# A change to a kernel

A Trainium2 kernel in raw Bass. Each change is traced through the code before it is run; then its result is given, and at the end why.

## The inputs

The reference program's inputs, by name, type and shape:

~~~text
x: float32 [32, 32, 256]
cond_2048: float32 [32, 256]
L0_cond_W_ih: float32 [256, 768]
L0_cond_W_hh: float32 [256, 768]
L0_cond_b_ih: float32 [768]
L0_cond_b_hh: float32 [768]
L0_ffn_w_router: float32 [256, 128]
L0_ffn_w_gate: float32 [256, 1024]
L0_ffn_w_up: float32 [256, 1024]
L0_ffn_w_down: float32 [128, 256]
L0_ffn_amplitudes: float32 [128, 8, 2]
L0_ffn_expert_scale: float32 [128]
L0_ffn_shared_w_gate: float32 [256, 256]
L0_ffn_shared_w_up: float32 [256, 256]
L0_ffn_shared_w_down: float32 [256, 256]
~~~

## The kernel

This version passes the check below. Parts that the changes do not touch are left out, as marked.

~~~python
from contextlib import ExitStack
import concourse.bass as bass
from concourse import mybir
F32 = mybir.dt.float32
F32R = mybir.dt.float32r
BF16 = mybir.dt.bfloat16
ALU = mybir.AluOpType
ACT = mybir.ActivationFunctionType
B, T, D = 32, 32, 256
P = 128
Q = 32
NJ = P // Q
FJ = D // NJ
KB = D // P
TC = P // B
NC = T // TC
E, K, I = 128, 8, 128
TOPK, EPS = 4, 1e-8
UW = 256
NU = K * I // UW + 1
NB = 3
LOWEST, HIGHEST = -3.0e38, 3.0e38
HN, R, Z, IN = 0, FJ, 2 * FJ, 3 * FJ
WARM = 10
SKEW = 2
EARLY = [4, 5, 6, 7, 10, 11, 14, 15, 18, 19, 22, 23, 26, 27, 30, 31]
EARLY_PAIRS = [[0], [1], [2], [3], [4, 5], [6, 7]]
TURN_PAIR = {0: 2, 2: 4, 3: 6}
KEEP_PAIR_SCALAR = {0: 2}
KEEP_PAIR_VECTOR = {2: 4, 3: 6}
HI_AT = [(0, 0), (0, 0), (0, 2), (2, 4), (4, 6), (6, 8), (8, 10)]
LO_VECTOR_AT = [[], [], [], [2], [4], [5], [8]]
LO_POOL_AT = [[], [], [0], [1], [3], [6], [7], [9]]
NE = len(EARLY)
def build(nc, x, cond, w_ih, w_hh, b_ih, b_hh, w_router, w_gate, w_up, w_down, amplitudes, expert_scale,
          sw_gate, sw_up, sw_down, out):
    with ExitStack() as ctx:
        def sb(name, shape, dt=F32):
            return ctx.enter_context(nc.sbuf_tensor(name, shape, dt))
        def bank(name):
            return ctx.enter_context(nc.psum_tensor(name, [P, 512], F32))
        def sem(name):
            return ctx.enter_context(nc.semaphore(name))
# ... lines 44 to 46 left out
        whi = sb("whi", [P, KB, 2, UW * NU], F32R)
        wlo = sb("wlo", [P, KB, 2, UW * NU], F32R)
        rraw = sb("rraw", [P, KB, E])
        wrouter = sb("wrouter", [P, KB, 2, E], F32R)
        draw = sb("draw", [P, 3, D])
        dhi_w = sb("dhi_w", [P, 3, D], F32R)
        dlo_w = sb("dlo_w", [P, 3, D], F32R)
# ... lines 54 to 73 left out
        hThi = sb("hThi", [P, 3, KB, B, TC], F32R)
        hTlo = sb("hTlo", [P, 3, KB, B, TC], F32R)
# ... lines 76 to 81 left out
        sc_out = sb("sc_out", [P, FJ, 2])
        th = sb("th", [P, 2, UW])
        p1 = sb("p1", [P, 2, UW])
        q = sb("q", [P, 2, K * I])
        shared = sb("shared", [P, 2, 2 * I])
        lx = sb("lx", [P, E + TOPK])
        v8 = sb("v8", [P, 8])
        keys = sb("keys", [P, 8])
        negmax = sb("negmax", [P, 1])
        ex = sb("ex", [P, E])
        exsum = sb("exsum", [P, 1])
        marked = sb("marked", [P, E + TOPK])
        em = sb("em", [P, E])
        sum4 = sb("sum4", [P, 1])
        den = sb("den", [P, 1])
        rec = sb("rec", [P, 1])
        emT = sb("emT", [P, P])
        coef = sb("coef", [P, 2, K])
        qc = sb("qc", [P, K * I])
        half = sb("half", [P, 4 * I])
        quarter = sb("quarter", [P, 2 * I])
        mixed = sb("mixed", [P, I])
        dhi = sb("dhi", [P, 2, 3, P], F32R)
        dlo = sb("dlo", [P, 2, 3, P], F32R)
        ot = sb("ot", [P, 2, D])
        gates = [bank("gates0"), bank("gates1")]
        unit_bank = [bank(f"unit{n}") for n in range(NB)]
        route = bank("route")
        turned = bank("turned")
        down = bank("down")
        LOGITS, EMT, COEF = slice(0, 2 * E), slice(2 * E, 3 * E), slice(3 * E, 3 * E + K)
        last_turned, last_down = gates[1], gates[0]
        early_bank = unit_bank + [turned, down]
        scaled_up = qc[:, 0:2 * UW].rearrange("p (n c) -> p n c", n=2)
        ld_bias = sem("ld_bias")
        ld_wih = [sem(f"ld_wih{s}") for s in range(KB)]
        ld_whh = sem("ld_whh")
        ld_h0 = sem("ld_h0")
        ld_x_first = sem("ld_x_first")
        ld_x = [sem(f"ld_x{pair}") for pair in range(NC // 2)]
        ld_mix = sem("ld_mix")
        ld_routed = [sem(f"ld_routed{pair}") for pair in range(2)]
        ld_shared = sem("ld_shared")
# ... lines 125 to 156 left out
        hTlo_ready = sem("hTlo_ready")
        logits_ready = sem("logits_ready")
        unit_ready = sem("unit_ready")
        th_ready = sem("th_ready")
        p1_ready = sem("p1_ready")
        q_ready = sem("q_ready")
        topk_step = sem("topk_step")
        ex_ready = sem("ex_ready")
        emT_turned = sem("emT_turned")
        emT_ready = sem("emT_ready")
        coef_psum = sem("coef_psum")
        coef_ready = sem("coef_ready")
        pool_mix = sem("pool_mix")
        turned_ready = sem("turned_ready")
        up_scaled = sem("up_scaled")
        dhi_ready = sem("dhi_ready")
        dlo_ready = sem("dlo_ready")
        dlo_last = sem("dlo_last")
        down_ready = sem("down_ready")
        out_ready = sem("out_ready")
        stored = [sem("stored0"), sem("stored1")]
        TOPK_STEPS = 7
        MIX_STEPS = 5
        PIECES = [(u, s) for u in range(NU) for s in range(KB)]
        LO_VECTOR = sum(LO_VECTOR_AT, [])
        LO_POOL = sum(LO_POOL_AT, [])
        LAST = NC - 1
        block = ctx.enter_context(nc.Block())
        def pairs(w):
            return w.rearrange("(p s) n -> p s n", s=KB)
        def natural(tile, columns):
            return tile[:, columns].rearrange("p (c s) -> p c s", s=KB)
        def by_block(tile, a):
            return tile[:, :, a].rearrange("p (s c) -> p c s", s=KB)
        def unit_order(p):
            return list(range(NU)) if p < NC - 1 else [NU - 1] + list(range(NU - 1))
        def load_x(queue, c0, c1):
            for c in range(c0, c1):
                queue.dma_start(xtok[:, c, :], x.rearrange("b (c t) d -> b c t d", t=TC)[:, c]).then_inc(ld_x[c // 2] if c else ld_x_first, 16)
        def x_block(t, s):
            return xT[:, t // TC, s, B * (t % TC):B * (t % TC + 1)]
        @block.sync
        def _(sp):
            load_x(sp, 0, 1)
            for s in range(KB):
                sp.dma_start(wih[:, s, :], pairs(w_ih)[:, s, :]).then_inc(ld_wih[s], 16)
            sp.dma_start(whh[:, :, 0:D], pairs(w_hh)[:, :, 2 * D:3 * D]).then_inc(ld_whh, 16)
            sp.dma_start(whh[:, :, D:3 * D], pairs(w_hh)[:, :, 0:2 * D]).then_inc(ld_whh, 16)
            sp.wait_ge(ld_wih[0], 16)
            load_x(sp, 2, NC)
            sp.dma_start(rraw[:, :, :], pairs(w_router)).then_inc(ld_router, 16)
            for pair in range(2):
                cols = slice(2 * UW * pair, 2 * UW * (pair + 1))
                for a, w in enumerate((w_gate, w_up)):
                    sp.dma_start(wraw[:, :, a, cols], pairs(w)[:, :, cols])\
                        .then_inc(ld_routed[pair], 16)
            for a, w in enumerate((sw_gate, sw_up)):
                sp.dma_start(wraw[:, :, a, K * I:K * I + 2 * I], pairs(w))\
                    .then_inc(ld_shared, 16)
            sp.dma_start(amp[:, :, :], amplitudes).then_inc(ld_mix, 16)
            sp.dma_start(scale_e[:, :], expert_scale.rearrange("(e o) -> e o", o=1)).then_inc(ld_mix, 16)
            sp.dma_start(draw[:, 0, :], w_down).then_inc(ld_down, 16)
            sp.dma_start(draw[:, 1:3, :], sw_down.rearrange("(s p) n -> p s n", p=P)).then_inc(ld_down, 16)
            def store(p):
                sp.wait_ge(out_ready, p + 1)
                sp.dma_start(out.rearrange("b (c t) d -> c b t d", t=TC)[p], ot[:, p % 2, :])\
                    .then_inc(stored[p % 2], 16)
            for p in range(NC):
                store(p)
            for parity in range(2):
                sp.wait_ge(stored[parity], 16 * (NC // 2))
        @block.gpsimd
        def _(pool):
# ... lines 230 to 238 left out
            def halves(t):
                c, k = t // TC, t % TC
                pool.wait_ge(hT_ready, t + 2)
                if k == 0 and c >= 3:
                    pool.wait_ge(unit_ready, NU * (c - 2))
                pool.tensor_copy(hThi[:, c % 3, :, :, k], hT[:, c % 2, :, k, :]).then_inc(hThi_ready, 1)
                pool.wait_ge(hThi_ready, t + 1)
                pool.tensor_tensor(hTlo[:, c % 3, :, :, k], hT[:, c % 2, :, k, :],
                                   hThi[:, c % 3, :, :, k].bitcast(F32), ALU.subtract).then_inc(hTlo_ready, 1)
            def scale_basis(p, part):
                if part == 0:
                    pool.wait_ge(coef_ready, p + 1)
                pool.wait_ge(q_ready, NU * p + 2 * (part + 1))
                ks, cols = slice(K // 2 * part, K // 2 * (part + 1)), slice(K // 2 * I * part, K // 2 * I * (part + 1))
                pool.tensor_tensor(qc[:, cols].rearrange("p (k i) -> p k i", i=I),
                                   q[:, p % 2, cols].rearrange("p (k i) -> p k i", i=I),
                                   coef[:, p % 2, ks].rearrange("p (k o) -> p k o", o=1).to_broadcast([P, K // 2, I]),
                                   ALU.mult).then_inc(pool_mix, 1)
            def add_basis(p):
                pool.wait_ge(pool_mix, MIX_STEPS * p + 2)
                pool.tensor_tensor(half[:, :], qc[:, 0:4 * I], qc[:, 4 * I:8 * I], ALU.add).then_inc(pool_mix, 1)
                pool.wait_ge(pool_mix, MIX_STEPS * p + 3)
                pool.tensor_tensor(quarter[:, :], half[:, 0:2 * I], half[:, 2 * I:4 * I], ALU.add)\
                    .then_inc(pool_mix, 1)
                pool.wait_ge(pool_mix, MIX_STEPS * p + 4)
                if p >= 1:
                    pool.wait_ge(turned_ready, p)
                pool.tensor_tensor(mixed[:, :], quarter[:, 0:I], quarter[:, I:2 * I], ALU.add)\
                    .then_inc(pool_mix, 1)
            def lo_piece(i):
                u, s = PIECES[i]
                cols = slice(UW * u, UW * (u + 1))
                pool.wait_ge(w_hi, i + 2)
                for a in range(2):
                    last = pool.tensor_tensor(wlo[:, s, a, cols], wraw[:, s, a, cols], whi[:, s, a, cols].bitcast(F32),
                                              ALU.subtract)
                last.then_inc(w_lo_pool, 1)
            def lo_down():
                pool.wait_ge(w_hi, len(PIECES) + 2)
                for a in range(3):
                    last = pool.tensor_tensor(dlo_w[:, a, :], draw[:, a, :], dhi_w[:, a, :].bitcast(F32), ALU.subtract)
                last.then_inc(w_lo_pool, 1)
            def mixing(f):
                p, k = f // TC, f % TC
                if p >= 0 and k == 3:
                    scale_basis(p, 0)
                if p >= 1 and k == 0:
                    scale_basis(p - 1, 1)
                    add_basis(p - 1)
# ... lines 288 to 301 left out
            scaled = q[:, LAST % 2, :]
            pool.wait_ge(q_ready, NU * LAST + 3)
            pool.tensor_tensor(half[:, 0:2 * I], scaled[:, 0:2 * I], scaled[:, 2 * I:4 * I], ALU.add)\
                .then_inc(tail_mix, 1)
            pool.wait_ge(tail_mix, 1)
            pool.wait_ge(q_ready, NU * LAST + 4)
            pool.tensor_tensor(quarter[:, :], half[:, 0:2 * I], scaled[:, 4 * I:6 * I], ALU.add).then_inc(tail_mix, 1)
        @block.scalar
        def _(act):
            for name, dst in ((b_ih, bi4), (b_hh, bh4)):
                act.dma_start(dst[:, :, :], name.rearrange("(g j c) -> j g c", g=3, j=NJ)).then_inc(ld_bias, 16)
            for j in range(NJ):
                act.dma_start(h0[Q * j:Q * (j + 1), :], cond[:, FJ * j:FJ * (j + 1)]).then_inc(ld_h0, 16)
            load_x(act, 1, 2)
            def keep_bias():
                act.wait_ge(bias_raised, 1)
                act.activation(bias[:, :], down[:, 0:4 * FJ], ACT.Copy).then_inc(bias_ready, 1)
            def load_gates(t):
                if t == 2:
                    act.wait_ge(bias_ready, 1)
                if t == EARLY[0]:
                    act.wait_ge(early_hn, 1)
                if t in EARLY:
                    act.wait_ge(early_ready, EARLY.index(t) // 2 + 1)
                act.activation(gates[t % 2][:, 0:4 * FJ], early[:, EARLY.index(t), :] if t in EARLY else bias[:, :],
                               ACT.Copy).then_inc(gates_loaded, 1)
            def keep_x_pair(c):
                act.wait_ge(x_raised, c + 2)
                act.activation(xT[:, c:c + 2, :, :].rearrange("p c s (t b) -> p (c s) t b", t=TC),
                               route[:, 0:4 * P].rearrange("p (a b t) -> p a t b", a=2 * KB, t=TC), ACT.Copy)\
                    .then_inc(x_pair_turned, 1)
            def tanh_rz(t):
                act.wait_ge(gates_ready, t + 1)
                act.activation(trz[:, :], gates[t % 2][:, R:R + 2 * FJ], ACT.Tanh, scale=0.5).then_inc(rz_ready, 1)
                act.wait_ge(rz_ready, t + 1)
                act.activation(by_block(sc_mul, 1), natural(trz, slice(FJ, 2 * FJ)), ACT.Copy, bias=0.5, scale=-0.5)\
                    .then_inc(omz_ready, 1)
            def tanh_n(t):
                act.wait_ge(pre_ready, t + 1)
                act.activation(by_block(sc_add, 0), natural(pre, slice(0, FJ)), ACT.Tanh).then_inc(n_ready, 1)
            def hi_router():
                act.wait_ge(ld_router, 16)
                act.activation(wrouter[:, :, 0, :], rraw[:, :, :], ACT.Copy).then_inc(w_hi, 1)
            def hi_pieces(first, end):
                for u, s in PIECES[first:end]:
                    cols = slice(UW * u, UW * (u + 1))
                    act.wait_ge(ld_routed[u // 2] if u < NU - 1 else ld_shared, 16 * 2)
                    act.activation(whi[:, s, :, cols], wraw[:, s, :, cols], ACT.Copy).then_inc(w_hi, 1)
            def hi_down():
                act.wait_ge(ld_down, 32)
                act.activation(dhi_w[:, :, :], draw[:, :, :], ACT.Copy).then_inc(w_hi, 1)
            def tanh_gate(n):
                act.wait_ge(unit_ready, n + 1)
                if n >= 2:
                    act.wait_ge(p1_ready, n - 1)
                act.activation(th[:, n % 2, :], unit_bank[n % NB][:, 0:UW], ACT.Tanh, scale=0.5)\
                    .then_inc(th_ready, 1)
            def softmax_exp(p):
                act.wait_ge(topk_step, TOPK_STEPS * p + 3)
                act.activation(ex[:, :], lx[:, 0:E], ACT.Exp, bias=negmax[:, :], accum_out=exsum[:, :])\
                    .then_inc(ex_ready, 1)
            def copy_emT(p):
                act.wait_ge(emT_turned, p + 1)
                act.activation(emT[:, :], route[:, EMT], ACT.Copy).then_inc(emT_ready, 1)
            def scale_up(u):
                n = NU * LAST + 1 + u
                act.wait_ge(unit_ready, n + 1)
                if u == 0:
                    act.wait_ge(coef_ready, NC)
                    act.wait_ge(pool_mix, MIX_STEPS * (LAST - 1) + 3)
                if u >= 2:
                    act.wait_ge(q_ready, n - 1)
                for k in range(2):
                    last = act.activation(scaled_up[:, u % 2, I * k:I * (k + 1)],
                                          unit_bank[n % NB][:, UW + I * k:UW + I * (k + 1)], ACT.Copy,
                                          scale=coef[:, LAST % 2, 2 * u + k:2 * u + k + 1])
                last.then_inc(up_scaled, 1)
            def hi_turned(p, source, parts, step):
                act.wait_ge(turned_ready, step)
                if p >= 2:
                    act.wait_ge(down_ready, p - 1)
                act.activation(dhi[:, p % 2, parts, :], source[:, 0:3 * P].rearrange("p (a b) -> p a b", a=3)[:, parts],
                               ACT.Copy).then_inc(dhi_ready, 1)
            def prepare(t):
                if t + 2 < T:
                    load_gates(t + 2)
                if t == 1:
                    hi_router()
                if t in KEEP_PAIR_SCALAR:
                    keep_x_pair(KEEP_PAIR_SCALAR[t])
                if t < len(HI_AT):
                    hi_pieces(*HI_AT[t])
            def slot(f):
                p, k = f // TC, f % TC
                if p < 0:
                    return
                if k == 0:
                    if p >= 1:
                        tanh_gate(NU * p - 1)
                elif k == 1:
                    softmax_exp(p)
                    tanh_gate(NU * p)
                elif k == 2:
                    tanh_gate(NU * p + 1)
                    copy_emT(p)
                    if p >= 1:
                        hi_turned(p - 1, turned, slice(0, 3), p)
                elif k == 3:
                    tanh_gate(NU * p + 2)
                    tanh_gate(NU * p + 3)
                    if p == 0:
                        hi_down()
            keep_bias()
            for c in range(NC):
                for k in range(TC):
                    t = TC * c + k
                    tanh_rz(t)
                    tanh_n(t)
                    prepare(t)
                    slot(t - TC - SKEW)
            for f in range(T - TC - SKEW, TC * LAST):
                slot(f)
            tanh_gate(NU * LAST - 1)
            softmax_exp(LAST)
            tanh_gate(NU * LAST)
            copy_emT(LAST)
            for u in range(NU - 1):
                scale_up(u)
                tanh_gate(NU * LAST + 1 + u)
                if u == 0:
                    hi_turned(LAST, last_turned, slice(1, 3), LAST)
                if u == 1:
                    hi_turned(LAST - 1, turned, slice(0, 3), LAST + 1)
            hi_turned(LAST, last_turned, slice(0, 1), LAST + 2)
        @block.tensor
        def _(pe):
            def spread_bias(dst, fresh):
                for j in range(NJ):
                    last = pe.matmul(dst[Q * j:Q * (j + 1), 0:4 * FJ], pick4[:, j, :], bsum[:, :],
                                     start=fresh, stop=True, skip_group_check=True)
                return last
            def turn_x(c, dst, half):
                pe.wait_ge(ld_x_first if c == 0 else ld_x[c // 2], 16 if c < 2 else 32)
                for s in range(KB):
                    last = pe.transpose(dst[:, 2 * P * half + P * s:2 * P * half + P * (s + 1)],
                                        xtok[:, c, :].rearrange("p (f s) -> p s f", s=KB)[:, s, :], ident[:, :])
                last.then_inc(x_raised, 1)
            def wait_x(t):
                c = t // TC
                if c < 2:
                    pe.wait_ge(x_turned, c + 1)
                elif c < 4:
                    pe.wait_ge(x_pair_turned, 1)
                else:
                    pe.wait_ge(x_turned, c // 2 + 1)
# ... lines 457 to 469 left out
            def early_x_pair(n):
# ... lines 471 to 475 left out
                for a, t in enumerate(EARLY[2 * n:2 * n + 2]):
                    wait_x(t)
                    for s in range(KB):
                        for j in range(NJ):
                            last = pe.matmul(dst[Q * j:Q * (j + 1), 4 * FJ * a + R:4 * FJ * (a + 1)], x_block(t, s),
                                             wih[:, s, :].rearrange("p (g j c) -> p j g c", g=3, j=NJ)[:, j],
                                             start=(s == 0), stop=(s == KB - 1), skip_group_check=True)
                last.then_inc(early_raised, 1)
            def turn_x_pair(c):
                wait_x(TC * (c - 1))
                turn_x(c, route, 0)
                turn_x(c + 1, route, 1)
            def h_part(t):
# ... lines 489 to 494 left out
                for s in range(KB):
                    for j in range(NJ):
                        st = hT0[:, B * s:B * (s + 1)] if t == 0 else hT[:, (t - 1) // TC % 2, s, (t - 1) % TC, :]
                        last = pe.matmul(g[Q * j:Q * (j + 1), HN:HN + 3 * FJ], st,
                                         whh[:, s, :].rearrange("p (g j c) -> p j g c", g=3, j=NJ)[:, j],
                                         start=False, stop=(s == KB - 1), skip_group_check=True)
                last.then_inc(gates_ready, 1)
            def wait_low(u, s):
                i = PIECES.index((u, s))
                if i in LO_VECTOR:
                    pe.wait_ge(w_lo, LO_VECTOR.index(i) + 2)
                else:
                    pe.wait_ge(w_lo_pool, LO_POOL.index(i) + 1)
            def three(dst, p, u, blocks):
                cols = slice(UW * u, UW * (u + 1))
                for s in blocks:
                    if p == 0:
                        pe.wait_ge(w_hi, PIECES.index((u, s)) + 2)
                    for n, (st, w) in enumerate(((hThi, whi), (hTlo, whi), (hThi, wlo))):
                        if p == 0 and n == 2:
                            wait_low(u, s)
                        last = pe.matmul(dst, st[:, p % 3, s, :, :].rearrange("p b t -> p (b t)"), w[:, s, :, cols],
                                         start=(s == 0 and n == 0), stop=(s == KB - 1 and n == 2))
                return last
            def logits(p):
# ... lines 520 to 524 left out
                for s in range(KB):
                    pe.matmul(route[:, LOGITS], hThi[:, p % 3, s, :, :].rearrange("p b t -> p (b t)"),
                              wrouter[:, s, :, :].rearrange("p a e -> p (a e)"),
                              start=(s == 0), stop=False, skip_group_check=True)
                pe.wait_ge(hTlo_ready, TC * (p + 1))
                for s in range(KB):
                    last = pe.matmul(route[:, 0:E], hTlo[:, p % 3, s, :, :].rearrange("p b t -> p (b t)"),
                                     wrouter[:, s, 0, :], start=False, stop=(s == KB - 1), skip_group_check=True)
                last.then_inc(logits_ready, 1)
            def unit(n, blocks):
                p = n // NU
                u = unit_order(p)[n % NU]
                if 0 in blocks:
                    if n >= NB:
                        pe.wait_ge(q_ready, n - NB + 1)
                    else:
                        pe.wait_ge(early_ready, 1 + max(i for i in range(NE // 2) if i % len(early_bank) == n))
                last = three(unit_bank[n % NB][:, :].rearrange("p (g n) -> p g n", g=2), p, u, blocks)
                if KB - 1 in blocks:
                    last.then_inc(unit_ready, 1)
            def turn_em(p):
                pe.wait_ge(topk_step, TOPK_STEPS * p + 5)
                pe.transpose(route[:, EMT], em[:, :], ident[:, :]).then_inc(emT_turned, 1)
            def coefficients(p):
                if p == 0:
                    pe.wait_ge(mix_step, 6)
                pe.wait_ge(emT_ready, p + 1)
                pe.matmul(route[:, COEF], emT[:, :], mix[:, :], start=True, stop=True).then_inc(coef_psum, 1)
            def turn_hidden(p):
                pe.wait_ge(q_ready, NU * (p + 1))
                pe.wait_ge(pool_mix, MIX_STEPS * (p + 1))
                if p >= 1:
                    pe.wait_ge(dlo_ready, p)
                else:
                    pe.wait_ge(early_ready, NE // 2)
                pe.transpose(turned[:, 0:P], mixed[:, :], ident[:, :])
                pe.transpose(turned[:, P:2 * P], shared[:, p % 2, 0:P], ident[:, :])
                pe.transpose(turned[:, 2 * P:3 * P], shared[:, p % 2, P:2 * P], ident[:, :]).then_inc(turned_ready, 1)
            def project(p):
                if p == 0:
                    pe.wait_ge(w_lo_pool, len(LO_POOL) + 1)
                pe.wait_ge(dlo_ready, p + 1)
                if p >= 1:
                    pe.wait_ge(out_ready, p)
                for a in range(3):
                    for n, (st, w) in enumerate(((dhi, dhi_w), (dhi, dlo_w), (dlo, dhi_w))):
                        last = pe.matmul(down[:, 0:D], st[:, p % 2, a, :], w[:, a, :],
                                         start=(a == 0 and n == 0), stop=(a == 2 and n == 2))
                last.then_inc(down_ready, 1)
            def last_shared_turned():
                pe.wait_ge(q_ready, NU * LAST + 1)
                for a in range(1, 3):
                    last = pe.transpose(last_turned[:, P * a:P * (a + 1)], shared[:, LAST % 2, P * (a - 1):P * a],
                                        ident[:, :])
                last.then_inc(turned_ready, 1)
            def last_shared_projected():
                pe.wait_ge(dlo_last, 1)
                for a in range(1, 3):
                    for n, (st, w) in enumerate(((dhi, dhi_w), (dhi, dlo_w), (dlo, dhi_w))):
                        pe.matmul(last_down[:, 0:D], st[:, LAST % 2, a, :], w[:, a, :],
                                  start=(a == 1 and n == 0), stop=False, skip_group_check=True)
            def last_mixed_turned():
                pe.wait_ge(tail_mix, 2)
                for n, part in enumerate((quarter[:, 0:I], quarter[:, I:2 * I], q[:, LAST % 2, 6 * I:7 * I],
                                          q[:, LAST % 2, 7 * I:8 * I])):
                    if n == 2:
                        pe.wait_ge(q_ready, NU * NC)
                    last = pe.matmul(last_turned[:, 0:P], part, ident[:, :], start=(n == 0), stop=(n == 3))
                last.then_inc(turned_ready, 1)
            def last_mixed_projected():
                pe.wait_ge(dhi_ready, LAST + 2)
                for n, (st, w) in enumerate(((dhi, dhi_w), (dhi, dlo_w), (dlo, dhi_w))):
                    if n == 2:
                        pe.wait_ge(dlo_last, 2)
                    last = pe.matmul(last_down[:, 0:D], st[:, LAST % 2, 0, :], w[:, 0, :],
                                     start=False, stop=(n == 2), skip_group_check=True)
                last.then_inc(down_ready, 1)
            def prepare(t):
                if t < len(EARLY_PAIRS):
                    for n in EARLY_PAIRS[t]:
                        early_x_pair(n)
                if t in TURN_PAIR:
                    turn_x_pair(TURN_PAIR[t])
            def filler(f):
                p, k = f // TC, f % TC
                if p >= 0:
                    if k == 0 and p == 0:
                        pe.wait_ge(x_turned, 4)
                    if k == 0:
                        logits(p)
                        unit(NU * p, range(KB))
                        unit(NU * p + 1, [0])
                    if k == 1:
                        unit(NU * p + 1, [1])
                        unit(NU * p + 2, range(KB))
                    if k == 2:
                        turn_em(p)
# ... lines 622 to 625 left out
                    if k == 3:
                        if p >= 1:
                            project(p - 1)
                        unit(NU * p + 4, range(KB))
            def keep_warm(count, dst=turned):
                for _ in range(count):
                    pe.matmul(dst[:, 0:2 * P], empty[:, 0:P], empty[:, :], start=True, stop=True, skip_group_check=True)
# ... lines 633 to 637 left out
            pe.wait_ge(bias_step, 3)
            spread_bias(down, True).then_inc(bias_raised, 1)
            spread_bias(gates[0], False)
            spread_bias(gates[1], False)
# ... lines 642 to 648 left out
            keep_warm(3)
            for c in range(NC):
                for k in range(TC):
                    t = TC * c + k
                    h_part(t)
                    if 1 <= t < T - 1 and t + 1 not in EARLY:
                        x_part(t + 1)
                    prepare(t)
                    filler(t - TC - SKEW)
            for f in range(T - TC - SKEW, TC * LAST):
                filler(f)
            n = NU * LAST
            logits(LAST)
            unit(n, range(KB))
            unit(n + 1, range(KB))
            turn_em(LAST)
            unit(n + 2, [0])
            coefficients(LAST)
            last_shared_turned()
            unit(n + 2, [1])
            turn_hidden(LAST - 1)
            unit(n + 3, range(KB))
            unit(n + 4, range(KB))
            last_shared_projected()
            project(LAST - 1)
            last_mixed_turned()
            last_mixed_projected()
        @block.vector
        def _(dve):
            dve.memset(empty[:, :], 0.0).then_inc(empty_ready, 1)
            dve.memset(pick4[:, :, :], 0.0).then_inc(zeroed, 1)
            dve.memset(ident[:, :], 0.0).then_inc(zeroed, 1)
            dve.memset(sc_mul[:, :, :], 0.0).then_inc(zeroed, 1)
            dve.memset(lx[:, E:E + TOPK], LOWEST).then_inc(zeroed, 1)
            dve.memset(keys[:, TOPK:8], LOWEST).then_inc(zeroed, 1)
            dve.wait_ge(ld_bias, 32)
            dve.tensor_copy(bsum[:, HN:HN + FJ], bh4[:, 2, :]).then_inc(bias_step, 1)
            dve.tensor_tensor(bsum[:, R:R + 2 * FJ].rearrange("j (g c) -> j g c", g=2),
                              bi4[:, 0:2, :], bh4[:, 0:2, :], ALU.add).then_inc(bias_step, 1)
            dve.tensor_copy(bsum[:, IN:IN + FJ], bi4[:, 2, :]).then_inc(bias_step, 1)
            dve.wait_ge(bias_step, 3)
            dve.wait_ge(zeroed, 5)
            def keep_x(c):
                dve.wait_ge(x_raised, c + 1)
                dve.tensor_copy(xT[:, c, :, :].rearrange("p s (t b) -> p s t b", t=TC),
                                (route, unit_bank[2])[c][:, 0:2 * P].rearrange("p (s b t) -> p s t b", s=KB, t=TC))\
                    .then_inc(x_turned, 1)
            def keep_x_pair(c):
                dve.wait_ge(x_raised, c + 2)
                dve.tensor_copy(xT[:, c:c + 2, :, :].rearrange("p c s (t b) -> p (c s) t b", t=TC),
                                route[:, 0:4 * P].rearrange("p (a b t) -> p a t b", a=2 * KB, t=TC))\
                    .then_inc(x_turned, 1)
            def keep_early(n):
                dve.wait_ge(early_raised, n + 1)
                if n == 0:
                    dve.wait_ge(bias_ready, 1)
                dve.tensor_tensor(early[:, 2 * n:2 * n + 2, R:4 * FJ],
                                  early_bank[n % len(early_bank)][:, :].rearrange("p (a c) -> p a c", a=2)[:, :, R:4 * FJ],
                                  bias[:, R:4 * FJ].rearrange("p (o c) -> p o c", o=1).to_broadcast([P, 2, 3 * FJ]),
                                  ALU.add).then_inc(early_ready, 1)
            keep_x(0)
            dve.wait_ge(ld_h0, 16 * NJ)
            dve.transpose(hT0[:, :].rearrange("p (s b) -> p s b", s=KB), h0[:, :].rearrange("p (c s) -> p s c", s=KB)).then_inc(hT_ready, 1)
            dve.tensor_scalar(hhalf[:, :], h0[:, :], 0.5, None, ALU.mult).then_inc(hhalf_ready, 1)
            keep_x(1)
            def gru_step(t):
# ... lines 715 to 717 left out
                dve.scalar_tensor_tensor(out=m[:, :], in0=trz[:, 0:FJ], scalar=1.0, in1=g[:, HN:HN + FJ],
                                         op0=ALU.add, op1=ALU.mult).then_inc(m_ready, 1)
                dve.wait_ge(m_ready, t + 1)
                dve.scalar_tensor_tensor(out=pre[:, :], in0=m[:, :], scalar=0.5, in1=g[:, IN:IN + FJ],
                                         op0=ALU.mult, op1=ALU.add).then_inc(pre_ready, 1)
                dve.wait_ge(hhalf_ready, t + 1)
                dve.scalar_tensor_tensor(out=by_block(sc_add, 1), in0=natural(trz, slice(FJ, 2 * FJ)), scalar=1.0,
                                         in1=natural(hhalf, slice(0, FJ)),
                                         op0=ALU.add, op1=ALU.mult).then_inc(blend_ready, 1)
                dve.wait_ge(blend_ready, t + 1)
                dve.wait_ge(n_ready, t + 1)
                dve.tensor_tensor_scan(sc_out[:, :, :].rearrange("p f a -> p (f a)"),
                                       sc_mul[:, :, :].rearrange("p f a -> p (f a)"),
                                       sc_add[:, :, :].rearrange("p f a -> p (f a)"),
                                       0.0, ALU.mult, ALU.add).then_inc(h_ready, 1)
                dve.wait_ge(h_ready, t + 1)
                if k == 0 and c >= 2:
                    dve.wait_ge(hTlo_ready, TC * (c - 1))
                dve.transpose(hT[:, c % 2, :, k, :], sc_out[:, :, 1]).then_inc(hT_ready, 1)
                dve.tensor_scalar(natural(hhalf, slice(0, FJ)), by_block(sc_out, 1), 0.5, None, ALU.mult).then_inc(hhalf_ready, 1)
            def lo_router():
                dve.wait_ge(w_hi, 1)
                dve.tensor_tensor(wrouter[:, :, 1, :], rraw[:, :, :],
                                  wrouter[:, :, 0, :].bitcast(F32), ALU.subtract).then_inc(w_lo, 1)
            def lo_piece(i):
                u, s = PIECES[i]
                cols = slice(UW * u, UW * (u + 1))
                dve.wait_ge(w_hi, i + 2)
                dve.tensor_tensor(wlo[:, s, :, cols], wraw[:, s, :, cols], whi[:, s, :, cols].bitcast(F32),
                                  ALU.subtract).then_inc(w_lo, 1)
            def mixing_table(step):
# ... lines 749 to 752 left out
                if step == 0:
                    dve.tensor_tensor(amp2[:, :, :], amp[:, :, :], amp[:, :, :], ALU.mult).then_inc(mix_step, 1)
                elif step == 1:
                    dve.tensor_tensor(pk[:, :], amp2[:, :, 0], amp2[:, :, 1], ALU.add).then_inc(mix_step, 1)
                elif step == 2:
                    dve.tensor_reduce(psum_k[:, :], pk[:, :], mybir.AxisListType.X, ALU.add).then_inc(mix_step, 1)
                elif step == 3:
                    dve.tensor_scalar(prec[:, :], psum_k[:, :], EPS, None, ALU.add).then_inc(mix_step, 1)
                elif step == 4:
                    dve.reciprocal(prec[:, :], prec[:, :]).then_inc(mix_step, 1)
# ... lines 763 to 765 left out
            def gated_p1(n):
                dve.wait_ge(th_ready, n + 1)
                if n >= 2:
                    dve.wait_ge(q_ready, n - 1)
                dve.scalar_tensor_tensor(out=p1[:, n % 2, :], in0=th[:, n % 2, :], scalar=1.0,
                                         in1=unit_bank[n % NB][:, 0:UW], op0=ALU.add, op1=ALU.mult)\
                    .then_inc(p1_ready, 1)
            def gated_q(n):
                p = n // NU
                u = unit_order(p)[n % NU]
                dve.wait_ge(p1_ready, n + 1)
                if n % NU == 0 and p >= 2:
                    dve.wait_ge(pool_mix, MIX_STEPS * (p - 2) + 2)
                dst = q[:, p % 2, UW * u:UW * (u + 1)] if u < NU - 1 else shared[:, p % 2, :]
                dve.scalar_tensor_tensor(out=dst, in0=p1[:, n % 2, :], scalar=0.5, in1=unit_bank[n % NB][:, UW:2 * UW],
                                         op0=ALU.mult, op1=ALU.mult).then_inc(q_ready, 1)
            def scaled_q(u):
                n = NU * LAST + 1 + u
                dve.wait_ge(p1_ready, n + 1)
                dve.wait_ge(up_scaled, u + 1)
                dve.tensor_tensor(q[:, LAST % 2, UW * u:UW * (u + 1)], p1[:, n % 2, :], scaled_up[:, u % 2, :],
                                  ALU.mult).then_inc(q_ready, 1)
            def copy_logits(p):
                dve.wait_ge(logits_ready, p + 1)
                dve.tensor_reduce(lx[:, 0:E], route[:, LOGITS].rearrange("p (a e) -> p e a", a=2), mybir.AxisListType.X,
                                  ALU.add).then_inc(lx_ready, 1)
            def topk_max(p):
                dve.wait_ge(lx_ready, p + 1)
                dve.max(v8[:, :], lx[:, 0:E]).then_inc(topk_step, 1)
            def topk_keys(p):
                dve.wait_ge(topk_step, TOPK_STEPS * p + 1)
                dve.tensor_scalar(negmax[:, :], v8[:, 0:1], -1.0, None, ALU.mult).then_inc(topk_step, 1)
                dve.tensor_copy(keys[:, 0:TOPK], v8[:, 0:TOPK]).then_inc(topk_step, 1)
            def topk_mark(p):
                dve.wait_ge(topk_step, TOPK_STEPS * p + 3)
                dve.match_replace(out=marked[:, :], in_to_replace=keys[:, :], in_values=lx[:, :],
                                  imm_value=HIGHEST).then_inc(topk_step, 1)
            def topk_em(p):
                dve.wait_ge(topk_step, TOPK_STEPS * p + 4)
                dve.wait_ge(ex_ready, p + 1)
                dve.scalar_tensor_tensor(out=em[:, :], in0=marked[:, 0:E], scalar=HIGHEST, in1=ex[:, :],
                                         op0=ALU.is_equal, op1=ALU.mult, accum_out=sum4[:, :]).then_inc(topk_step, 1)
            def topk_den(p):
                dve.wait_ge(topk_step, TOPK_STEPS * p + 5)
                dve.scalar_tensor_tensor(out=den[:, :], in0=exsum[:, :], scalar=EPS, in1=sum4[:, :],
                                         op0=ALU.mult, op1=ALU.add).then_inc(topk_step, 1)
            def topk_rec(p):
                dve.wait_ge(topk_step, TOPK_STEPS * p + 6)
                dve.reciprocal(rec[:, :], den[:, :]).then_inc(topk_step, 1)
            def scale_coefficients(p):
                dve.wait_ge(topk_step, TOPK_STEPS * (p + 1))
                dve.wait_ge(coef_psum, p + 1)
                dve.tensor_scalar(coef[:, p % 2, :], route[:, COEF], rec[:, :], 0.5 if p == LAST else 1.0,
                                  ALU.mult, ALU.mult).then_inc(coef_ready, 1)
            def lo_turned(p, source, parts, step):
                dve.wait_ge(dhi_ready, step)
                dve.tensor_tensor(dlo[:, p % 2, parts, :],
                                  source[:, 0:3 * P].rearrange("p (a b) -> p a b", a=3)[:, parts],
                                  dhi[:, p % 2, parts, :].bitcast(F32), ALU.subtract)\
                    .then_inc(dlo_ready if p < LAST else dlo_last, 1)
            def residual(p, source):
                dve.wait_ge(down_ready, p + 1)
                if p >= 2:
                    dve.wait_ge(ld_x[p // 2], 32)
                else:
                    dve.wait_ge(ld_x_first if p == 0 else ld_x[0], 16)
                if p >= 2:
                    dve.wait_ge(stored[p % 2], 16 * (p // 2))
                dve.tensor_tensor(ot[:, p % 2, :], source[:, 0:D], xtok[:, p, :], ALU.add).then_inc(out_ready, 1)
            def prepare(t):
                if t < len(EARLY_PAIRS):
                    for n in EARLY_PAIRS[t]:
                        keep_early(n)
                if t in KEEP_PAIR_VECTOR:
                    keep_x_pair(KEEP_PAIR_VECTOR[t])
                if t == 2:
                    lo_router()
                if t < len(LO_VECTOR_AT):
                    for i in LO_VECTOR_AT[t]:
                        lo_piece(i)
            def slot(f):
# ... lines 847 to 881 left out
                elif k == 3:
# ... lines 883 to 886 left out
                    if 1 <= p < LAST - 1:
                        residual(p - 1, down)
            for c in range(NC):
                for k in range(TC):
                    gru_step(TC * c + k)
                    prepare(TC * c + k)
                    slot(TC * c + k - TC - SKEW)
            for f in range(T - TC - SKEW, TC * LAST):
                slot(f)
            n = NU * LAST
            copy_logits(LAST)
            topk_max(LAST)
            topk_keys(LAST)
            gated_p1(n - 1)
            topk_mark(LAST)
            gated_q(n - 1)
            topk_em(LAST)
            topk_den(LAST)
            gated_p1(n)
            topk_rec(LAST)
            gated_q(n)
            residual(LAST - 2, down)
            scale_coefficients(LAST)
            for u in range(NU - 1):
                gated_p1(n + 1 + u)
                scaled_q(u)
                if u == 0:
                    lo_turned(LAST, last_turned, slice(1, 3), LAST)
                if u == 1:
                    lo_turned(LAST - 1, turned, slice(0, 3), LAST + 1)
            residual(LAST - 1, down)
            lo_turned(LAST, last_turned, slice(0, 1), LAST + 2)
            residual(LAST, last_down)
_INS = ['x', 'cond_2048', 'L0_cond_W_ih', 'L0_cond_W_hh', 'L0_cond_b_ih', 'L0_cond_b_hh', 'L0_ffn_w_router',
        'L0_ffn_w_gate', 'L0_ffn_w_up', 'L0_ffn_w_down', 'L0_ffn_amplitudes', 'L0_ffn_expert_scale',
        'L0_ffn_shared_w_gate', 'L0_ffn_shared_w_up', 'L0_ffn_shared_w_down']
_OUT = ((B, T, D), 'float32')
def kernel(**inputs):
    import numpy as _np
    import concourse.bacc as _bacc
    from concourse import mybir as _mybir
    from concourse.bass_utils import run_bass_kernel_spmd as _run
    nc = _bacc.Bacc("TRN2", target_bir_lowering=False, num_devices=1)
    arrays, args = {}, []
    for name in _INS:
        a = _np.ascontiguousarray(inputs[name])
        arrays[f"in_{name}_dram"] = a
        args.append(nc.dram_tensor(f"in_{name}_dram", a.shape, _mybir.dt.from_np(a.dtype), kind="ExternalInput").ap())
    shape, dtype = _OUT
    out = nc.dram_tensor("out_0_dram", shape, _mybir.dt.from_np(_np.dtype(dtype)), kind="ExternalOutput").ap()
# ... lines 937 to 940 left out
~~~

## The check

Each version is built for the chip and then run in the instruction-level simulator with its race detector on. The run must end, and the outputs must be finite and agree with the reference within bounds. A version can fail by a data race, a semaphore race, a deadlock, NaN or inf, wrong values, a read of memory that it has not written, or a refusal by the build. The simulator fills memory that was never written with NaN and refuses most reads of bytes that still belong to an earlier tile. The race detector takes semaphore waits and drains, with what follows from them, as order. Queue order serves between TensorE's matmuls and transposes, except in the row-tile case below; on another engine it does not order a compute instruction's write after an earlier compute instruction's read, whatever the distance. It also counts as data races, when nothing orders them, two engines on one PSUM bank and 32-partition quadrant, reads included; two matmuls from different row tiles of one tiling mode into one bank and quadrant; and two Pool instructions in which different Q7 cores both read or both write the same 16 partitions, the cores being counted from each operand's start partition. A wait on an engine's compute instruction covers its earlier compute instructions. Most reads of SBUF or PSUM bytes last written under another tensor's name are refused, padding included.

## Change 1, to the kernel above

~~~diff
--- before.py
+++ after.py
@@ -103,6 +103,7 @@
         mixed = sb("mixed", [P, I])
         dhi = sb("dhi", [P, 2, 3, P], F32R)
         dlo = sb("dlo", [P, 2, 3, P], F32R)
+        last_mixed = sb("last_mixed", [P, P])
         ot = sb("ot", [P, 2, D])
         gates = [bank("gates0"), bank("gates1")]
         unit_bank = [bank(f"unit{n}") for n in range(NB)]
@@ -172,6 +173,7 @@
         dhi_ready = sem("dhi_ready")
         dlo_ready = sem("dlo_ready")
         dlo_last = sem("dlo_last")
+        last_mixed_ready = sem("last_mixed_ready")
         down_ready = sem("down_ready")
         out_ready = sem("out_ready")
         stored = [sem("stored0"), sem("stored1")]
@@ -376,6 +378,16 @@
                                           unit_bank[n % NB][:, UW + I * k:UW + I * (k + 1)], ACT.Copy,
                                           scale=coef[:, LAST % 2, 2 * u + k:2 * u + k + 1])
                 last.then_inc(up_scaled, 1)
+            def last_half(k):
+                n = NU * NC - 1
+                bank = unit_bank[(n + k) % NB]
+                cols = slice(I * k, I * (k + 1))
+                act.wait_ge(unit_ready, n + k + 1)
+                act.wait_ge(p1_ready, n - 1)
+                act.activation(th[:, n % 2, cols], bank[:, 0:I], ACT.Tanh, scale=0.5).then_inc(th_ready, 1)
+                act.wait_ge(q_ready, n - 1)
+                act.activation(scaled_up[:, 1, cols], bank[:, I:2 * I], ACT.Copy,
+                               scale=coef[:, LAST % 2, K - 2 + k:K - 1 + k]).then_inc(up_scaled, 1)
             def hi_turned(p, source, parts, step):
                 act.wait_ge(turned_ready, step)
                 if p >= 2:
@@ -425,14 +437,15 @@
             softmax_exp(LAST)
             tanh_gate(NU * LAST)
             copy_emT(LAST)
-            for u in range(NU - 1):
+            for u in range(NU - 2):
+                tanh_gate(NU * LAST + 1 + u)
                 scale_up(u)
-                tanh_gate(NU * LAST + 1 + u)
                 if u == 0:
                     hi_turned(LAST, last_turned, slice(1, 3), LAST)
                 if u == 1:
                     hi_turned(LAST - 1, turned, slice(0, 3), LAST + 1)
-            hi_turned(LAST, last_turned, slice(0, 1), LAST + 2)
+            last_half(0)
+            last_half(1)
         @block.tensor
         def _(pe):
             def spread_bias(dst, fresh):
@@ -542,6 +555,16 @@
                 last = three(unit_bank[n % NB][:, :].rearrange("p (g n) -> p g n", g=2), p, u, blocks)
                 if KB - 1 in blocks:
                     last.then_inc(unit_ready, 1)
+            def last_half(k):
+                n = NU * NC - 1
+                cols = slice(I * (K - 2 + k), I * (K - 1 + k))
+                pe.wait_ge(q_ready, n + k - NB + 1)
+                dst = unit_bank[(n + k) % NB][:, 0:2 * I].rearrange("p (g n) -> p g n", g=2)
+                for s in range(KB):
+                    for i, (st, w) in enumerate(((hThi, whi), (hTlo, whi), (hThi, wlo))):
+                        last = pe.matmul(dst, st[:, LAST % 3, s, :, :].rearrange("p b t -> p (b t)"), w[:, s, :, cols],
+                                         start=(s == 0 and i == 0), stop=(s == KB - 1 and i == 2))
+                last.then_inc(unit_ready, 1)
             def turn_em(p):
                 pe.wait_ge(topk_step, TOPK_STEPS * p + 5)
                 pe.transpose(route[:, EMT], em[:, :], ident[:, :]).then_inc(emT_turned, 1)
@@ -587,17 +610,14 @@
                 pe.wait_ge(tail_mix, 2)
                 for n, part in enumerate((quarter[:, 0:I], quarter[:, I:2 * I], q[:, LAST % 2, 6 * I:7 * I],
                                           q[:, LAST % 2, 7 * I:8 * I])):
-                    if n == 2:
-                        pe.wait_ge(q_ready, NU * NC)
+                    if n >= 2:
+                        pe.wait_ge(q_ready, NU * NC + n - 2)
                     last = pe.matmul(last_turned[:, 0:P], part, ident[:, :], start=(n == 0), stop=(n == 3))
                 last.then_inc(turned_ready, 1)
             def last_mixed_projected():
-                pe.wait_ge(dhi_ready, LAST + 2)
-                for n, (st, w) in enumerate(((dhi, dhi_w), (dhi, dlo_w), (dlo, dhi_w))):
-                    if n == 2:
-                        pe.wait_ge(dlo_last, 2)
-                    last = pe.matmul(last_down[:, 0:D], st[:, LAST % 2, 0, :], w[:, 0, :],
-                                     start=False, stop=(n == 2), skip_group_check=True)
+                pe.wait_ge(last_mixed_ready, 1)
+                last = pe.matmul(last_down[:, 0:D], last_mixed[:, :], draw[:, 0, :],
+                                 start=False, stop=True, skip_group_check=True)
                 last.then_inc(down_ready, 1)
             def prepare(t):
                 if t < len(EARLY_PAIRS):
@@ -668,7 +688,8 @@
             unit(n + 2, [1])
             turn_hidden(LAST - 1)
             unit(n + 3, range(KB))
-            unit(n + 4, range(KB))
+            last_half(0)
+            last_half(1)
             last_shared_projected()
             project(LAST - 1)
             last_mixed_turned()
@@ -785,6 +806,21 @@
                 dve.wait_ge(up_scaled, u + 1)
                 dve.tensor_tensor(q[:, LAST % 2, UW * u:UW * (u + 1)], p1[:, n % 2, :], scaled_up[:, u % 2, :],
                                   ALU.mult).then_inc(q_ready, 1)
+            def last_half(k):
+                n = NU * NC - 1
+                cols = slice(I * k, I * (k + 1))
+                dve.wait_ge(th_ready, n + k + 1)
+                dve.wait_ge(q_ready, n - 1)
+                dve.scalar_tensor_tensor(out=p1[:, n % 2, cols], in0=th[:, n % 2, cols], scalar=1.0,
+                                         in1=unit_bank[(n + k) % NB][:, 0:I], op0=ALU.add, op1=ALU.mult)\
+                    .then_inc(p1_ready, 1)
+                dve.wait_ge(p1_ready, n + k + 1)
+                dve.wait_ge(up_scaled, NU - 1 + k)
+                dve.tensor_tensor(q[:, LAST % 2, I * (K - 2 + k):I * (K - 1 + k)], p1[:, n % 2, cols],
+                                  scaled_up[:, 1, cols], ALU.mult).then_inc(q_ready, 1)
+            def keep_last_mixed():
+                dve.wait_ge(turned_ready, LAST + 2)
+                dve.tensor_copy(last_mixed[:, :], last_turned[:, 0:P]).then_inc(last_mixed_ready, 1)
             def copy_logits(p):
                 dve.wait_ge(logits_ready, p + 1)
                 dve.tensor_reduce(lx[:, 0:E], route[:, LOGITS].rearrange("p (a e) -> p e a", a=2), mybir.AxisListType.X,
@@ -907,15 +943,17 @@
             gated_q(n)
             residual(LAST - 2, down)
             scale_coefficients(LAST)
-            for u in range(NU - 1):
+            for u in range(NU - 2):
                 gated_p1(n + 1 + u)
                 scaled_q(u)
                 if u == 0:
                     lo_turned(LAST, last_turned, slice(1, 3), LAST)
                 if u == 1:
                     lo_turned(LAST - 1, turned, slice(0, 3), LAST + 1)
+            last_half(0)
+            last_half(1)
             residual(LAST - 1, down)
-            lo_turned(LAST, last_turned, slice(0, 1), LAST + 2)
+            keep_last_mixed()
             residual(LAST, last_down)
 _INS = ['x', 'cond_2048', 'L0_cond_W_ih', 'L0_cond_W_hh', 'L0_cond_b_ih', 'L0_cond_b_hh', 'L0_ffn_w_router',
         'L0_ffn_w_gate', 'L0_ffn_w_up', 'L0_ffn_w_down', 'L0_ffn_amplitudes', 'L0_ffn_expert_scale',
~~~

### Trace

1. The diff, hunk by hunk.
- New SBUF tensor `last_mixed` [128, 128] F32, 512 bytes per partition.
- New semaphore `last_mixed_ready`.
- ACT: new `last_half(k)`. It reads one of `unit_bank`, writes `th` and `scaled_up[:, 1]`, and raises `th_ready` and `up_scaled`.
- ACT tail: the loop runs `NU - 2` = 3 trips instead of 4, and `tanh_gate(NU * LAST + 1 + u)` now comes before `scale_up(u)`. The last `hi_turned` is removed and two halves are added.
- PE: new `last_half(k)`, which writes columns 0:256 of a unit bank and raises `unit_ready`.
- PE `last_mixed_turned`: waits on `q_ready` 40 and 41. `last_mixed_projected`: one plain F32 matmul replaces three.
- PE tail: `unit(n + 4, ...)` becomes two halves.
- DVE: new `last_half(k)` and `keep_last_mixed`.
- DVE tail: the loop has 3 trips, then the halves, and `keep_last_mixed` replaces the last `lo_turned`.

2. Numbers. NC = 8, NU = 5, LAST = 7, NB = 3. The last token group has units 35 (shared) and 36, 37, 38, 39 (u = 0..3). Banks by `n % NB`: 35 on 2, 36 on 0, 37 on 1, 38 on 2. The halves of 39 go to bank 39 % 3 = 0 and bank 40 % 3 = 1.

3. PE halves: does a bank get overwritten early? `pe.wait_ge(q_ready, n + k - NB + 1)` is 37 for k = 0 and 38 for k = 1. A value of 37 means that `scaled_q(0)` of unit 36 is done, and it waited for `up_scaled` 1 and `p1_ready` 37. So every reader of bank 0 has finished. The same holds for bank 1 at 38. The columns are 128*(6+k), that is 768:896 and 896:1024 of `whi` and `wlo`, whose rows hold 1280. The output is 2 x 128 floats, gate in 0:128 and up in 128:256, within one bank. Closed.

4. Counts. `unit_ready` reaches 39 after unit 38, then 40 and 41; ACT waits for `n + k + 1` = 40 and 41. `th_ready` goes to 40 and 41; DVE waits for 40 and 41. `up_scaled` is 3 after three `scale_up`, then 4 and 5; DVE waits for `NU - 1 + k` = 4 and 5. `p1_ready` becomes 40 and 41, each waited for before its product. `q_ready` becomes 40 and 41, which `last_mixed_turned` awaits at n = 2 and n = 3. No count is missing, and the waits form no cycle: PE needs only 37 and 38 for the halves.

5. Buffer reuse. `th[:, 1]` was last read by p1 of unit 37, covered by `act.wait_ge(p1_ready, n - 1)` = 38. `p1[:, 1]` was last read by `scaled_q(1)`, covered by `q_ready` 38. `scaled_up[:, 1]` was also last read by `scaled_q(1)`, covered by ACT's `q_ready` 38. Closed.

6. Reordered ACT loop, trip u = 0. Order on ACT now: `tanh_gate(36)` reads bank 0 columns 0:256 and raises `th_ready` to 37. Then `scale_up(0)` waits for `unit_ready` 37, `coef_ready` 8 and `pool_mix` 33, and reads bank 0 columns 256:512 in two copies. On DVE, `gated_p1(36)` waits for `th_ready` 37 and `q_ready` 35, then reads `unit_bank[0][:, 0:UW]`. Question: does anything keep the `scale_up(0)` reads and the `gated_p1(36)` read of bank 0 apart?

7. Test, one direction: p1 after the copies. `gated_p1` has no wait on `up_scaled`; that wait is in `scaled_q`, one instruction later. `th_ready` 37 covers ACT instructions up to the tanh only, and the copies now follow the tanh. Before the change the copies stood ahead of the tanh, so `th_ready` covered them too; the swap removed that cover. The other direction: copies after p1. `scale_up` waits on `unit_ready`, `coef_ready`, `pool_mix` and, from u = 2, on `q_ready` n - 1. `coef_ready` 8 is raised by `scale_coefficients(LAST)`, which DVE runs before `gated_p1(36)`, so it does not imply p1. `pool_mix` 33 concerns the previous group. None implies `p1_ready` 37. The pair is unordered, on the same bank and all four quadrants.

8. Different columns do not help. The Trainium skill's page on PSUM says that ScalarE reading and VectorE reading one bank and quadrant at once is a collision even at disjoint columns, with wrong data for readers. The check counts reads against reads as a race too.

9. Middle trip u = 1, bank 1: `tanh_gate(37)` raises `th_ready` 38, p1 of unit 37 may start, and `scale_up(1)` has only `unit_ready` 38 to wait for. Unordered. Trip u = 2, bank 2: `scale_up(2)` waits for `q_ready` 37, which is unit 36's product, while p1 of unit 38 waits for `th_ready` 39 and `q_ready` 37. Unordered again.

10. The halves repeat it. ACT `last_half(0)` raises `th_ready` 40 after the tanh, then waits for `q_ready` 38 and copies `bank[:, I:2 * I]` of bank 0. DVE `last_half(0)` needs `th_ready` 40 and `q_ready` 38 and reads bank 0 columns 0:128. It waits for `up_scaled` 4 only after its p1. The wait on `q_ready` 38 can be met before either begins, so it orders nothing between them. The same on bank 1 for k = 1.

11. Tail. `turned_ready` counts 7 from `turn_hidden` 0..6, plus 1 from the shared part, plus 1 from the mixed part: 9 = `LAST + 2`, which `keep_last_mixed` awaits. `dlo_last` is raised once and awaited at 1. `last_mixed` is fully written by `tensor_copy` before `last_mixed_ready` 1, and both operands of the new matmul are F32. `draw[:, 0, :]` was loaded before `hi_down`, whose `w_hi` count gates `lo_down`, which gates `project(0)` by `w_lo_pool`; so PE sees it in order. The matmul adds onto `last_down` with `start=False`, where `last_shared_projected` already wrote the same 256 columns. The values agree in form. Closed.

12. Weighing. Counts, reuse and arithmetic hold. The fault is the swap of tanh before the up-scaling: VectorE is released on a bank that ScalarE is about to read again, in every trip of the tail and in both halves. The first is bank 0, unit 36. Both reads become ready right after the tanh, so the overlap is not remote, and in any case no semaphore orders them. The forecast is a data race by a PSUM bank conflict.

Verdict before the run: it fails with a data race (chance of passing: 4 in 100).

### Result

The version failed with a data race.

~~~text
PsumBankConflict: PSUM bank conflict (core 0): Activation READ(unit0) and the earlier DVE READ(unit0) both use PSUM bank 2, partitions 0-31, and nothing orders them: the earlier instruction is DVE instruction #383 and engine Activation is only synchronized with DVE instructions through #382.
Prior Instruction I-2851 : DVE TensorScalarPtr wait:S[q_ready]>=35 out=[dt.float32@p1_set:[[512, 128], [1, 256]]] in=[dt.float32@th_set:[[512, 128], [1, 256]], 1, dt.float32@unit0_set:[[512, 128], [1, 256]]] op0=AluOpType.add reverse0=False op1=AluOpType.mult reverse1=False apply_transpose=False is_tensor_scalar_addr=False is_scalar_tensor_tensor=True is_tensor_tensor_scan=False negate_second_output=False  update:S[p1_ready]++1
Current Instruction I-784 : ACT Activation wait:S[pool_mix]>=33 out=[dt.float32@qc_set:[[1024, 128], [1, 128]]] in=[dt.float32@unit0_set+256:[[512, 128], [1, 128]], 0, dt.float32@coef_set+8:[[16, 128], [1, 1]], 0] func=ActivationFunctionType.Copy 
~~~

## Trying a fix

Steps 6 and 7 found it: DVE #383 is `gated_p1(36)`, waiting for `q_ready` 35, and I-784 is `scale_up(0)`, waiting for `pool_mix` 33, on `unit0`. Steps 9 and 10 list its repeats. Awaiting each `p1_ready` before copying keeps the new tanh-first order.

~~~diff
--- before.py
+++ after.py
@@ -372,4 +372,5 @@
                     act.wait_ge(coef_ready, NC)
                     act.wait_ge(pool_mix, MIX_STEPS * (LAST - 1) + 3)
+                act.wait_ge(p1_ready, n + 1)
                 if u >= 2:
                     act.wait_ge(q_ready, n - 1)
@@ -386,4 +387,5 @@
                 act.wait_ge(p1_ready, n - 1)
                 act.activation(th[:, n % 2, cols], bank[:, 0:I], ACT.Tanh, scale=0.5).then_inc(th_ready, 1)
+                act.wait_ge(p1_ready, n + k + 1)
                 act.wait_ge(q_ready, n - 1)
                 act.activation(scaled_up[:, 1, cols], bank[:, I:2 * I], ACT.Copy,
~~~

Waits for `p1_ready` 37, 38, 39, 40 and 41 put each up copy after VectorE's read of that bank. No cycle arises: each p1 needs the preceding tanh and older products, and only the product needs the copy. No tensor or increment is added. The remaining risk is a second fault in the halves or the plain F32 projection, which the first run never reached; their counts and buffer reuse agree. Chance of passing: 88 in 100.

The patched version passed the check.

The pass confirms that the two added waits suffice together; neither hunk was tested alone, and the patched version was not run on a chip. It is a cure by order: the tanh stays first, and each copy waits for VectorE's p1 of that unit or half. It gives up the copy's chance to be issued before that p1 finishes. The `q_ready` waits before the copies in `scale_up` and `last_half` are now implied.

## Why change 1 failed

Two engines may not be on one PSUM bank and quadrant without an order between them; the check counts reads against reads. The Trainium skill's PSUM page says overlapping ScalarE and VectorE reads, even of disjoint columns, raise an error and mostly return wrong data, so on a chip the kernel's result would be harmed when they overlap (not run). Before the change the copies stood ahead of the tanh, so `th_ready` covered them.

The trace in hindsight. The forecast of the trace was right. Steps 6 and 7 decided it and hold: they name the pair that the message reports. The failing run confirms the first trip only; the conflicts of steps 9 and 10, in trips u = 1 and u = 2 and in both halves, follow from the code but were not reached. The patched version orders all of them by `p1_ready`. Its pass also agrees with steps 3, 4, 5 and 11 on bank reuse, counts and the new projection. No deciding step rested on left-out lines.

To carry over. When two instructions of one engine that use the same PSUM bank and quadrant are swapped, check which of them raises the semaphore that releases another engine onto it; without an order between the engines, even reads of disjoint columns there conflict.
